# A change to a kernel

A Trainium2 kernel in raw Bass. Each change is traced through the code before it is run; then its result is given, and at the end why.

## The inputs

From the reference program:

~~~python
kernel_name = 'mk_vit_tower_postln_d4_tok_img768_r4_233254'
~~~

The reference program's inputs, by name, type and shape:

~~~text
x: float32 [32, 3, 84, 84]
L0_tok_offset_w: float32 [512, 3, 16, 16]
L0_tok_offset_b: float32 [512]
L0_tok_dconv_w: float32 [192, 3, 16, 16]
L0_tok_bn_gamma: float32 [192]
L0_tok_bn_beta: float32 [192]
L0_attn_Wq: float32 [192, 192]
L0_attn_Wkv: float32 [192, 192]
L0_attn_Wo_ctx: float32 [192, 192]
L0_attn_bo_ctx: float32 [192]
L0_attn_Wo_lat: float32 [192, 192]
L0_attn_bo_lat: float32 [192]
L0_attn_ln_g: float32 [16]
L0_attn_ln_b: float32 [16]
L0_ffn_Wg: float32 [192, 8]
L0_ffn_W1: float32 [8, 192, 1024]
L0_ffn_W2: float32 [8, 512, 192]
L1_attn_Wq: float32 [768, 192]
L1_attn_bq: float32 [768]
L1_attn_Wk: float32 [192, 192]
L1_attn_bk: float32 [192]
L1_attn_Wv: float32 [192, 192]
L1_attn_bv: float32 [192]
L1_attn_A: float32 [16, 16]
L1_attn_id_bias: float32 [48, 16]
L1_attn_sink_scalars: float32 [48, 1, 1]
L1_attn_v_nulls: float32 [4, 192]
L1_attn_Wo: float32 [4, 192, 192]
L1_attn_bo: float32 [4, 192]
L1_ffn_Wg: float32 [8, 192]
L1_ffn_bg: float32 [8]
L1_ffn_Wqkv: float32 [576, 192]
L1_ffn_bqkv: float32 [576]
L1_ffn_Wproj: float32 [192, 192]
L1_ffn_bproj: float32 [192]
L1_ffn_A: float32 [8, 16, 192]
L1_ffn_ba: float32 [8, 16]
L1_ffn_Bm: float32 [8, 576, 16]
L1_ffn_bb: float32 [8, 576]
L2_attn_qkv_w: float32 [576, 192]
L2_attn_proj_w: float32 [192, 192]
L2_attn_proj_b: float32 [192]
L2_ffn_gate_weight: float32 [16, 192]
L2_ffn_Wg: float32 [16, 768, 192]
L2_ffn_Wu: float32 [16, 768, 192]
L2_ffn_Wd: float32 [16, 192, 768]
L2_ffn_Ws_g: float32 [384, 192]
L2_ffn_Ws_u: float32 [384, 192]
L2_ffn_Ws_d: float32 [192, 384]
L3_attn_Wq: float32 [192, 192]
L3_attn_bq: float32 [192]
L3_attn_Wk: float32 [192, 192]
L3_attn_bk: float32 [192]
L3_attn_Wv: float32 [192, 192]
L3_attn_bv: float32 [192]
L3_attn_Wp: float32 [192, 192]
L3_attn_bp: float32 [192]
L3_ffn_W_qkv: float32 [576, 192]
L3_ffn_b_qkv: float32 [576]
L3_ffn_W_gate: float32 [8, 192]
L3_ffn_b_gate: float32 [8]
L3_ffn_A: float32 [8, 16, 192]
L3_ffn_B_lora: float32 [8, 576, 16]
L3_ffn_W_proj: float32 [192, 192]
L3_ffn_b_proj: float32 [192]
~~~

## The kernel

This version passes the check below. Parts that the changes do not touch are left out, as marked.

~~~python
from contextlib import ExitStack, contextmanager
import numpy as np
import concourse.bass as bass
from concourse import mybir
F32 = mybir.dt.float32
U32 = mybir.dt.uint32
TO_INTEGER = 1.5 * 2 ** 23
ALU = mybir.AluOpType
ACT = mybir.ActivationFunctionType
AX_X = mybir.AxisListType.X
IMAGES, TOKENS, DIM = 32, 25, 192
HEADS, HEAD_DIM = 12, 16
QUAD = 32
IMG_PER_TILE = 4
P = QUAD * IMG_PER_TILE
TILES = IMAGES // IMG_PER_TILE
# ... lines 17 to 50 left out
    def sem(self, name):
        s = self.nc.alloc_semaphore(name=self.prefix + name)
        self.sems.append(s)
        return s
# ... lines 55 to 68 left out
        def _(pool):
            nc.gpsimd.memset(tw.identity[:], 0.0).then_inc(zeroed, 1)
            nc.gpsimd.memset(tw.eps[:], LN_EPS)
            nc.gpsimd.memset(tw.minus_half[:], -0.5)
            pool.wait_ge(zeroed, 1)
            nc.gpsimd.affine_select(out=tw.identity[:], in_=tw.identity[:], compare_op=ALU.not_equal, fill=1.0,
                                    base=0, pattern=[[-1, P]], channel_multiplier=1).then_inc(ready, 1)
            pool.wait_ge(ready, 1)
class TokenNorm:
    def __init__(self, tw, name):
        self.tw = tw
        self.counted, self.aggregated, self.logged, self.rooted = (tw.sem(name + x) for x in ("_norm_counted", "_norm_aggregated", "_norm_logged", "_norm_rooted"))
    def count(self, dve, t):
        tw = self.tw
        tw.nc.vector.bn_stats(tw.moments[:, t, :], tw.y[:, t, :]).then_inc(self.counted, 1)
        if t:
            dve.wait_ge(self.counted, t)
            tw.nc.vector.bn_aggr(tw.mean_var[:, t - 1, :], tw.moments[:, t - 1, :]).then_inc(self.aggregated, 1)
    def end_count(self, dve):
        tw = self.tw
        dve.wait_ge(self.counted, TILES)
        tw.nc.vector.bn_aggr(tw.mean_var[:, TILES - 1, :], tw.moments[:, TILES - 1, :]).then_inc(self.aggregated, 1)
        dve.wait_ge(self.aggregated, TILES)
    def root(self, act):
        self.tw.nc.scalar.preload_act_table_set("natural_log_exp_and_others")
        self.root_part(act, 0, TILES)
        act.wait_ge(self.rooted, TILES)
    def root_part(self, act, first, end):
        tw = self.tw
        act.wait_ge(self.aggregated, end)
        tw.nc.scalar.activation(tw.rstd[:, first:end], tw.mean_var[:, first:end, 1:2], ACT.Ln, bias=tw.eps[:]).then_inc(self.logged, end - first)
        act.wait_ge(self.logged, end)
        tw.nc.scalar.activation(tw.rstd[:, first:end], tw.rstd[:, first:end], ACT.Exp, scale=-0.5).then_inc(self.rooted, end - first)
class JoinedFront:
    def __init__(self, tw, name, m, wg, experts, norm_of, turn_banks, logit_bank, pair):
        self.tw, self.m, self.wg, self.experts, self.norm_of, self.pair = tw, m, wg, experts, norm_of, pair
        self.ps_hT = [bank[0:HALF, 0:HALVES * P] for bank in turn_banks]
        self.logits = logit_bank[:, 0:TILES * experts].rearrange("p (t e) -> p t e", t=TILES)
        self.normed, self.hT_in_psum, self.hT_ready, self.gated, self.logits_ready, self.counted = (
            tw.sem(name + "_front_" + x) for x in ("normed", "hT_in_psum", "hT_ready", "gated", "logits_ready", "counted"))
    def count_down(self, pool):
        if self.pair:
            self.tw.nc.gpsimd.iota(self.m.countdown[:], [[-1, 8]], base=8, channel_multiplier=0, allow_small_or_imprecise_dtypes=True).then_inc(self.counted, 1)
    def norm(self, dve, t):
        tw = self.tw
        dve.wait_ge(self.norm_of.rooted, t + 1)
        tw.nc.vector.tensor_scalar(self.m.h[:, t, :], tw.y[:, t, :], tw.mean[:, t], tw.rstd[:, t, :], ALU.subtract, ALU.mult).then_inc(self.normed, 1)
    def turn(self, pe, t):
        pe.wait_ge(self.normed, t + 1)
        if t >= 2:
            pe.wait_ge(self.hT_ready, t - 1)
        for k in range(HALVES):
            mm = self.tw.nc.tensor.transpose(self.ps_hT[t % 2][:, k * P:(k + 1) * P], self.m.h[:, t, k * HALF:(k + 1) * HALF], self.tw.identity[:])
        mm.then_inc(self.hT_in_psum, 1)
    def copy(self, eng, copy, t):
        eng.wait_ge(self.hT_in_psum, t + 1)
        copy(self.m.hT[0:HALF, :, t, :], self.ps_hT[t % 2].rearrange("q (k n) -> q k n", n=P)).then_inc(self.hT_ready, 1)
    def gate(self, pe, t):
        pe.wait_ge(self.hT_ready, t + 1)
        for k in range(HALVES):
            mm = self.tw.nc.tensor.matmul(self.logits[:, t, :], self.m.hT[0:HALF, k, t, :], self.wg[:, k, 0:self.experts], start=(k == 0), stop=(k == 1))
        mm.then_inc(self.gated, 1)
    def finish(self, dve):
        dve.wait_ge(self.gated, TILES)
        self.tw.nc.vector.tensor_copy(self.m.logits[:, :, 0:self.experts], self.logits).then_inc(self.logits_ready, 1)
        dve.wait_ge(self.logits_ready, 1)
        if self.pair:
            dve.wait_ge(self.counted, 1)
def rope_attention(tw, name, w, fetch):
    nc = tw.nc
    norm_of = TokenNorm(tw, name)
    PAIRS = TILES // 2
    IMAGES_2 = 2 * IMG_PER_TILE
    PAIR_TOKENS = IMAGES_2 * TOKENS
    WIDE = 4 * (HEAD_DIM + 1)
    CONTEXT = TOKENS + (TOKENS - LATENT)
    KINDS = (slice(0, CONTEXT), slice(CONTEXT, TOKENS))
    FIRST_Q, FIRST_K, LAST = 0, 1, 2
    scale = HEAD_DIM ** -0.5
# ... lines 148 to 153 stand in the diff
    v_in_psum, v_squared, v_summed, v_logged, v_inverse, v_spread, v_ready = (tw.sem(name + x) for x in ("_v_in_psum", "_v_squared", "_v_summed", "_v_logged", "_v_inverse", "_v_spread", "_v_ready"))
    scores_in_psum, masked, row_max, shifted, probs_ready = (tw.sem(name + x) for x in ("_scores_in_psum", "_masked", "_row_max", "_shifted", "_probs"))
    pT_in_psum, pT_ready = tw.sem(name + "_pT_in_psum"), tw.sem(name + "_pT_ready")
    out_in_psum, inv_ready, out_ready = tw.sem(name + "_out_in_psum"), tw.sem(name + "_inv_ready"), tw.sem(name + "_out_ready")
    outT_in_psum, outT_ready = tw.sem(name + "_outT_in_psum"), tw.sem(name + "_outT_ready")
    y_in_psum, y_ready = tw.sem(name + "_y_in_psum"), tw.sem(name + "_y_ready")
    with ExitStack() as ctx:
        def sb(nm, shape):
            return ctx.enter_context(nc.sbuf_tensor(name + nm, shape, F32))
        def pb(nm, shape):
            return ctx.enter_context(nc.psum_tensor(name + nm, shape, F32))
        hT = sb("hT", [P, 2, HALVES, 2, P])
        parts = sb("parts", [P, 2, 3, 2, PAIR_TOKENS])
        kr = sb("kr", [P, 2, 2, IMAGES_2, QUAD])
        qT = sb("qT", [P, 2, 2, IMAGES_2, QUAD])
        kd = sb("kd", [P, 2, 2, IMAGES_2, 4, QUAD])
        v_square = sb("v_square", [P, IMG_PER_TILE * GROUPS * HEAD_DIM])
        v_rstd = sb("v_rstd", [P, 2, IMG_PER_TILE * GROUPS])
        v_rstd_wide = sb("v_rstd_wide", [P, 2, IMG_PER_TILE * GROUPS, 4])
        v_heads = sb("v_heads", [P, 4, IMG_PER_TILE, GROUPS, 4, HEAD_DIM + 1])
        probs = sb("probs", [P, 2, GROUPS, 4, QUAD])
        pT = sb("pT", [P, 2, GROUPS, P])
        top = sb("top", [P, 2, HEADS])
        inv_sum = sb("inv_sum", [P, 2, HEADS])
        out = sb("out", [P, 2, DIM])
        outT = sb("outT", [P, 2, 2, HALVES, IMG_PER_TILE, QUAD])
        bank_v = [pb("bank_v0", [P, 512]), pb("bank_v1", [P, 512])]
        bank_a, bank_b = pb("bank_a", [P, 512]), pb("bank_b", [P, 512])
        bank_s, bank_t, bank_o = pb("bank_s", [P, 2, 512]), pb("bank_t", [P, 512]), pb("bank_o", [P, 512])
        v_cols = IMG_PER_TILE * GROUPS * HEAD_DIM
        ps_v = [bank[:, 0:v_cols].rearrange("p (x d) -> p x d", d=HEAD_DIM) for bank in bank_v]
        ps_hT = bank_a[0:HALF, 0:2 * P]
        group_cols = 4 * TOKENS
        score_at = [(0, 0), (1, 0), (0, group_cols)]
        ps_even = bank_s[:, 0, 0:2 * group_cols].rearrange("p (g a n) -> p g a n", g=2, n=TOKENS)
        ps_odd = bank_s[:, 1:2, 0:group_cols].rearrange("p g (a n) -> p g a n", n=TOKENS)
        ps_o = bank_o[:, 0:GROUPS * WIDE].rearrange("p (h d) -> p h d", d=HEAD_DIM + 1)
        ps_outT = bank_t[0:HALF, 0:HALVES * P]
        ps_y = bank_o[:, 0:DIM]
        ps_bias = bank_o[HALF:HALF + 1, 0:2 * DIM]
        bank_of = {FIRST_K: bank_b, LAST: bank_a, FIRST_Q: bank_b}
        def by_image(x):
            return x.rearrange("p (i n) -> p i n", n=TOKENS)
        block = ctx.enter_context(nc.Block())
        block.sync(fetch)
        @block.tensor
        def _(pe):
            def turn_tokens(t):
                if t:
                    pe.wait_ge(hT_ready, t)
                if t >= 2:
                    pe.wait_ge(turned[LAST], t // 2)
                for k in range(HALVES):
                    mm = nc.tensor.transpose(ps_hT[:, k * P:(k + 1) * P], tw.y[:, t, k * HALF:(k + 1) * HALF], tw.identity[:])
                mm.then_inc(hT_in_psum, 1)
            def project(f, b):
                pe.wait_ge(hT_ready, 2 * f + 2)
                if not f:
                    pe.wait_ge(tokens_cleared, 1)
                if b == FIRST_Q:
                    pe.wait_ge(turned[FIRST_K], f + 1)
                elif f:
                    pe.wait_ge(turned[FIRST_Q if b == FIRST_K else LAST], f)
                for turn in range(2):
                    for k in range(HALVES):
                        tokens = hT[:, f % 2, k].rearrange("q z (j n) -> q (z j) n", n=QUAD)[:, :, 0:TOKENS]
                        mm = nc.tensor.matmul(bank_of[b][:, turn * PAIR_TOKENS:(turn + 1) * PAIR_TOKENS], w["qk"][:, k, b, turn, :], tokens,
                                              start=(k == 0), stop=(k == 1))
                mm.then_inc(in_psum[b], 1)
            def project_values(t):
                f, z = t // 2, t % 2
                pe.wait_ge(k_wide, f + 1)
                pe.wait_ge(k_ready, f + 1)
                if t >= 2:
# ... lines 228 to 238 stand in the diff
                pe.wait_ge(rotated[FIRST_Q], f + 1)
                pe.wait_ge(k_wide, f + 1)
                pe.wait_ge(k_ready, f + 1)
                if t:
                    pe.wait_ge(masked, 2 * t)
                for g in range(GROUPS):
                    rows = slice(half, P) if g == 1 else slice(0, half)
                    bank, at = score_at[g]
                    for j in range(IMG_PER_TILE):
                        mm = nc.tensor.matmul(bank_s[QUAD * j:QUAD * (j + 1), bank, at:at + group_cols], qT[rows, f % 2, g // 2, z * IMG_PER_TILE + j, :],
                                              kd[rows, f % 2, g // 2, z * IMG_PER_TILE + j, :, 0:TOKENS], start=True, stop=True)
                mm.then_inc(scores_in_psum, 1)
            def turn_probs(t):
                pe.wait_ge(probs_ready, t + 1)
                if t >= 2:
                    pe.wait_ge(outT_ready, t - 1)
                for g in range(GROUPS):
                    mm = nc.tensor.transpose(bank_t[:, g * P:(g + 1) * P], probs[:, t % 2, g].rearrange("p a n -> p (a n)"), tw.identity[:])
                mm.then_inc(pT_in_psum, 1)
            def mix_values(t):
                pe.wait_ge(pT_ready, t + 1)
                pe.wait_ge(v_ready, t + 1)
                if t >= 2:
                    pe.wait_ge(y_ready, t - 1)
                elif not t:
                    pe.wait_ge(folded, 2)
                for g in range(GROUPS):
                    for j in range(IMG_PER_TILE):
                        at = slice(QUAD * j, QUAD * (j + 1))
                        mm = nc.tensor.matmul(bank_o[at, g * WIDE:(g + 1) * WIDE], pT[:, t % 2, g, at], v_heads[:, t % 4, j, g, :, :], start=True, stop=True)
                mm.then_inc(out_in_psum, 1)
            def turn_out(t):
                pe.wait_ge(out_ready, t + 1)
                pe.wait_ge(pT_ready, min(t + 2, TILES))
                if t:
                    pe.wait_ge(outT_ready, t)
                for k in range(HALVES):
                    mm = nc.tensor.transpose(ps_outT[:, k * P:(k + 1) * P], out[:, t % 2, k * HALF:(k + 1) * HALF], tw.identity[:])
                mm.then_inc(outT_in_psum, 1)
            def project_out(t):
                pe.wait_ge(outT_ready, t + 1)
                pe.wait_ge(out_ready, min(t + 2, TILES))
                if t:
                    pe.wait_ge(y_ready, t)
                else:
                    pe.wait_ge(scaled_out, 2)
                for c in range(2):
                    for k in range(HALVES):
                        mm = nc.tensor.matmul(ps_y, outT[:, t % 2, c, k].rearrange("q j n -> q (j n)"), w["proj"][:, c, k, :],
                                              start=(c == 0 and k == 0), stop=(c == 1 and k == 1))
                mm.then_inc(y_in_psum, 1)
            turn_tokens(0)
            turn_tokens(1)
            for i in range(-2, TILES + 2):
                f, z = i // 2 + 1, i % 2
                ahead = f < PAIRS
                if 0 <= i < TILES:
                    score(i)
                if 1 <= i <= TILES:
                    turn_probs(i - 1)
                if ahead and z == 0:
                    project(f, FIRST_K)
                    project(f, LAST)
                if 1 <= i <= TILES:
                    mix_values(i - 1)
                if ahead and z == 0:
                    project(f, FIRST_Q)
                if i >= 2:
                    turn_out(i - 2)
                if i == -2:
                    for c in range(2):
                        for k in range(HALVES):
                            mm = nc.tensor.matmul(ps_bias[:, c * DIM:(c + 1) * DIM], w["shift"][:], w["proj"][0:HALF, c, k, :], start=(k == 0), stop=(k == 1))
                    mm.then_inc(folded, 1)
                if f + 1 < PAIRS:
                    turn_tokens(2 * f + 2 + z)
                if 0 <= i + 1 < TILES:
                    project_values(i + 1)
# ... lines 317 to 319 left out
        def _(dve):
            nc.vector.memset(hT[HALF:P], 0.0).then_inc(tokens_cleared, 1)
            nc.vector.memset(qT[:, :, :, :, TOKENS:QUAD], 0.0)
            nc.vector.memset(kd[:, :, :, :, :, TOKENS:QUAD].rearrange("p z b i a n -> p (z b i a) n"), 0.0).then_inc(ends_cleared, 1)
# ... lines 324 to 352 left out
            def shift(t):
                dve.wait_ge(scores_in_psum, t + 1)
                dve.wait_ge(probs_cleared, 1)
# ... lines 356 to 380 left out
            def fold_norm():
                dve.wait_ge(folded, 1)
                bias = w["proj"][HALF:HALF + 1, :, 0, :]
                nc.vector.tensor_tensor(bias, bias, ps_bias.rearrange("q (c n) -> q c n", c=2), ALU.add).then_inc(folded, 1)
                rows = w["proj"][0:HALF].rearrange("q c k n -> q (c k n)")
                nc.vector.tensor_scalar(rows, rows, w["gain"][:], None, ALU.mult).then_inc(scaled_out, 2)
            for i in range(-2, TILES + 2):
                f, z = i // 2 + 1, i % 2
                ahead = f < PAIRS
                if 0 <= i < TILES:
                    sum_values(i)
                    shift(i)
                if ahead and z == 0:
                    turn(f, FIRST_K)
                    turn(f, LAST)
                if 1 <= i <= TILES:
                    divide(i - 1)
                if ahead and z == 0:
                    turn(f, FIRST_Q)
                if 0 <= i < TILES:
                    store_values(i)
                if i == -1:
                    fold_norm()
                if i >= 2:
                    add_residual(i - 2)
            norm_of.end_count(dve)
        @block.scalar
        def _(act):
            def store_tokens(t):
                act.wait_ge(hT_in_psum, t + 1)
                f, z = t // 2, t % 2
                if f >= 2:
                    act.wait_ge(in_psum[FIRST_Q], f - 1)
                nc.scalar.copy(hT[0:HALF, f % 2, :, z, :], ps_hT.rearrange("q (k n) -> q k n", n=P)).then_inc(hT_ready, 1)
            def square_values(t):
                act.wait_ge(v_in_psum, t + 1)
                if t:
                    act.wait_ge(v_summed, t)
                nc.scalar.activation(v_square[:], bank_v[t % 2][:, 0:v_cols], ACT.Square).then_inc(v_squared, 1)
            def invert_values(t):
                act.wait_ge(v_summed, t + 1)
                nc.scalar.activation(v_rstd[:, t % 2, :], v_rstd[:, t % 2, :], ACT.Ln, scale=1.0 / HEAD_DIM, bias=tw.eps[:]).then_inc(v_logged, 1)
                act.wait_ge(v_logged, t + 1)
                nc.scalar.activation(v_rstd[:, t % 2, :], v_rstd[:, t % 2, :], ACT.Exp, scale=-0.5).then_inc(v_inverse, 1)
            def exponent(t):
                act.wait_ge(shifted, t + 1)
                x = probs[:, t % 2, :, :, 0:TOKENS].rearrange("p g a n -> p (g a) n")
                nc.scalar.activation(x, x, ACT.Exp, scale=scale).then_inc(probs_ready, 1)
            def store_probs(t):
                act.wait_ge(pT_in_psum, t + 1)
                if t >= 2:
                    act.wait_ge(out_in_psum, t - 1)
                nc.scalar.copy(pT[:, t % 2].rearrange("p g n -> p (g n)"), bank_t[:, 0:GROUPS * P]).then_inc(pT_ready, 1)
            def store_out(t):
                act.wait_ge(outT_in_psum, t + 1)
                act.wait_ge(ones_ready, 1)
                if t >= 2:
                    act.wait_ge(y_in_psum, t - 1)
                for c, kind in enumerate(KINDS):
                    last = nc.scalar.copy(outT[0:HALF, t % 2, c, :, :, kind], ps_outT.rearrange("q (k j n) -> q k j n", k=HALVES, n=QUAD)[:, :, :, kind])
                last.then_inc(outT_ready, 1)
            nc.scalar.preload_act_table_set("natural_log_exp_and_others")
            store_tokens(0)
            store_tokens(1)
            for i in range(-2, TILES + 2):
                f, z = i // 2 + 1, i % 2
                if 0 <= i < TILES:
                    square_values(i)
                if 1 <= i <= TILES:
                    store_probs(i - 1)
                if 0 <= i < TILES:
                    invert_values(i)
                    exponent(i)
                if i >= 2:
                    store_out(i - 2)
                if f + 1 < PAIRS:
                    store_tokens(2 * f + 2 + z)
            norm_of.root(act)
        @block.gpsimd
# ... lines 460 to 465 stand in the diff
            everything, low, high = slice(0, P), slice(0, half), slice(half, P)
            for f in range(PAIRS):
                pool.wait_ge(turned[FIRST_K], f + 1)
                if f >= 2:
                    pool.wait_ge(scores_in_psum, 2 * f - 2)
                    pool.wait_ge(v_in_psum, 2 * f - 2)
                add(everything, kr, f, FIRST_K).then_inc(rotated[FIRST_K], 1)
                pool.wait_ge(turned[LAST], f + 1)
                pool.wait_ge(rotated[FIRST_K], f + 1)
                add(high, kr, f, LAST).then_inc(rotated[LAST], 1)
                pool.wait_ge(rotated[LAST], f + 1)
                shape = [half, IMAGES_2, 4, TOKENS]
                nc.gpsimd.tensor_tensor(kd[0:half, f % 2, 1, :, :, 0:TOKENS], kr[half:P, f % 2, 1, :, 0:TOKENS].unsqueeze(2).to_broadcast(shape),
                                        w["head_mask"][half:P, :].unsqueeze(1).unsqueeze(3).to_broadcast(shape), ALU.mult).then_inc(k_ready, 1)
                pool.wait_ge(k_ready, f + 1)
                shape = [P, IMAGES_2, 4, TOKENS]
                nc.gpsimd.tensor_tensor(kd[:, f % 2, 0, :, :, 0:TOKENS], kr[:, f % 2, 0, :, 0:TOKENS].unsqueeze(2).to_broadcast(shape),
                                        w["head_mask"][:].unsqueeze(1).unsqueeze(3).to_broadcast(shape), ALU.mult).then_inc(k_wide, 1)
                pool.wait_ge(k_wide, f + 1)
                add(low, qT, f, LAST).then_inc(last_q_rotated, 1)
                pool.wait_ge(last_q_rotated, f + 1)
                pool.wait_ge(turned[FIRST_Q], f + 1)
                add(everything, qT, f, FIRST_Q).then_inc(rotated[FIRST_Q], 1)
                pool.wait_ge(rotated[FIRST_Q], f + 1)
def attention(tw, name, kind, w, given=None, following=None):
    nc = tw.nc
    norm_of = TokenNorm(tw, name)
    PAIRS = TILES // 2
    PAIR_TOKENS = 2 * IMG_PER_TILE * TOKENS
    WIDE = 4 * (HEAD_DIM + 1)
    scale = HEAD_DIM ** -0.5
    adapted, unit = kind == "adapted", kind == "unit"
    ROWS = (HALF + 1, w["rows"]) if adapted else (P, P)
    normed, hT_in_psum, hT_ready = tw.sem(name + "_normed"), tw.sem(name + "_hT_in_psum"), tw.sem(name + "_hT_ready")
    ends_cleared = tw.sem(name + "_ends_cleared")
    ones_ready = tw.sem(name + "_ones")
    mix_cleared, q_cleared, v_cleared, probs_cleared = (tw.sem(name + x) for x in ("_mix_cleared", "_q_cleared", "_v_cleared", "_probs_cleared"))
    down_in_psum, mix_ready = tw.sem(name + "_down_in_psum"), tw.sem(name + "_mix_ready")
    a_in_psum, b_in_psum = tw.sem(name + "_a_in_psum"), tw.sem(name + "_b_in_psum")
    squared, sums_in_psum, logged, inverse = (tw.sem(name + x) for x in ("_squared", "_sums_in_psum", "_logged", "_inverse"))
    q_ready, k_first, k_scaled, k_ready, k_wide = (tw.sem(name + x) for x in ("_q_ready", "_k_first", "_k_scaled", "_k_ready", "_k_wide"))
    v_in_psum, v_act, v_dve = tw.sem(name + "_v_in_psum"), tw.sem(name + "_v_act"), tw.sem(name + "_v_dve")
    scores_in_psum, row_max, shifted, probs_ready = (tw.sem(name + x) for x in ("_scores_in_psum", "_row_max", "_shifted", "_probs"))
    pT_in_psum, pT_ready = tw.sem(name + "_pT_in_psum"), tw.sem(name + "_pT_ready")
    out_in_psum, inv_ready, out_ready = tw.sem(name + "_out_in_psum"), tw.sem(name + "_inv_ready"), tw.sem(name + "_out_ready")
    outT_in_psum, outT_ready = tw.sem(name + "_outT_in_psum"), tw.sem(name + "_outT_ready")
    y_in_psum, y_ready = tw.sem(name + "_y_in_psum"), tw.sem(name + "_y_ready")
    with ExitStack() as ctx:
        def sb(nm, shape):
            return ctx.enter_context(nc.sbuf_tensor(name + nm, shape, F32))
        def pb(nm, shape):
            return ctx.enter_context(nc.psum_tensor(name + nm, shape, F32))
        if adapted:
            mixT = sb("mixT", [P, 2, 2 * IMG_PER_TILE, QUAD])
        else:
            h = sb("h", [P, TILES, DIM])
            hT = sb("hT", [P, 2, HALVES, 2, P])
        if unit:
            square = sb("square", [P, 2, 3, PAIR_TOKENS])
            inv_std = sb("inv_std", [P, 2, 3, PAIR_TOKENS])
            k_unit = sb("k_unit", [P, 2, 2, PAIR_TOKENS])
        qT = sb("qT", [P, 2, 2, 2 * IMG_PER_TILE, QUAD])
        kd = sb("kd", [P, 2, 2, 2 * IMG_PER_TILE, 4, TOKENS])
        v_heads = sb("v_heads", [P, 4, IMG_PER_TILE, GROUPS, 4, HEAD_DIM + 1])
        probs = sb("probs", [P, 2, GROUPS, 4, QUAD])
        pT = sb("pT", [P, 2, GROUPS, P])
        top = sb("top", [P, 2, HEADS])
        inv_sum = sb("inv_sum", [P, 2, HEADS])
        out = sb("out", [P, 2, DIM])
        outT = sb("outT", [P, 2, HALVES, P])
        bank_h, bank_a, bank_b = pb("bank_h", [P, 512]), pb("bank_a", [P, 512]), pb("bank_b", [P, 512])
        bank_s, bank_t, bank_o = pb("bank_s", [P, GROUPS, 512]), pb("bank_t", [P, 512]), pb("bank_o", [P, 512])
        ps_v = bank_h[:, 0:IMG_PER_TILE * GROUPS * (HEAD_DIM + 1)].rearrange("p (x d) -> p x d", d=HEAD_DIM + 1)
        ps_s = bank_s[:, :, 0:4 * TOKENS].rearrange("p g (a n) -> p g a n", n=TOKENS)
        ps_o = bank_o[:, 0:GROUPS * WIDE].rearrange("p (h d) -> p h d", d=HEAD_DIM + 1)
        ps_outT = bank_t[0:HALF, 0:HALVES * P]
        ps_y = bank_o[:, 0:DIM]
        half = P // 2
        ps_q = (bank_a[:, 0:PAIR_TOKENS], bank_a[0:half, PAIR_TOKENS:2 * PAIR_TOKENS])
# ... lines 545 to 559 left out
        def _(pe):
# ... lines 561 to 622 left out
            def score(t):
# ... lines 624 to 630 left out
                for g in range(GROUPS):
                    rows = slice(half, P) if g == 1 else slice(0, half)
                    for j in range(IMG_PER_TILE):
                        mm = nc.tensor.matmul(bank_s[QUAD * j:QUAD * (j + 1), g, 0:4 * TOKENS], qT[rows, f % 2, g // 2, z * IMG_PER_TILE + j, :],
                                              kd[rows, f % 2, g // 2, z * IMG_PER_TILE + j, :, :], start=True, stop=True)
# ... lines 636 to 724 left out
        def _(dve):
# ... lines 726 to 744 left out
            def diagonal(rows, f, c, src):
                shape = [rows.stop - rows.start, 2 * IMG_PER_TILE, 4, TOKENS]
                return nc.vector.tensor_tensor(kd[0:shape[0], f % 2, c], by_image(src).unsqueeze(2).to_broadcast(shape),
# ... lines 748 to 767 left out
            def store_values(t):
# ... lines 769 to 772 left out
                for a in (2, 3):
                    rows = slice(QUAD * a, QUAD * a + TOKENS)
                    last = nc.vector.tensor_copy(v_heads[rows, t % 4, :, :, a, :].rearrange("p j g d -> p (j g) d"), ps_v[rows])
                last.then_inc(v_dve, 1)
            def shift(t):
                dve.wait_ge(scores_in_psum, t + 1)
                dve.wait_ge(probs_cleared, 1 if adapted else 2)
# ... lines 780 to 832 left out
        def _(act):
# ... lines 834 to 866 left out
            def store_values(t):
# ... lines 868 to 871 left out
                for a in (0, 1):
                    rows = slice(QUAD * a, QUAD * a + TOKENS)
                    last = nc.scalar.copy(v_heads[rows, t % 4, :, :, a, :].rearrange("p j g d -> p (j g) d"), ps_v[rows])
                last.then_inc(v_act, 1)
# ... lines 876 to 929 left out
        def _(pool):
# ... lines 931 to 936 left out
            nc.gpsimd.memset(probs[:], 0.0).then_inc(probs_cleared, 1)
            if not adapted:
                nc.gpsimd.memset(top[:], 0.0).then_inc(probs_cleared, 1)
            def store_keys(f):
# ... lines 941 to 944 left out
                nc.gpsimd.tensor_tensor(kd[:, f % 2, 0], by_image(k_unit[:, f % 2, 0]).unsqueeze(2).to_broadcast(shape),
# ... lines 946 to 953 left out
class BranchQueries:
# ... lines 955 to 958 left out
        self.tw, self.w = tw, w
# ... lines 960 to 987 left out
    def copy(self, act, banks):
        act.wait_ge(self.cleared, 1)
        for gp in range(self.PREP):
            act.wait_ge(self.in_psum, gp + 1)
            for k in range(HALVES):
# ... lines 993 to 995 left out
                last = self.tw.nc.scalar.copy(dst, src.unsqueeze(2).to_broadcast([rows, 8, 2, HEAD_DIM]))
            last.then_inc(self.copied, 1)
# ... lines 998 to 1017 left out
def branch_attention(tw, name, w, queries, following):
# ... lines 1019 to 1040 left out
    with ExitStack() as ctx:
# ... lines 1042 to 1223 left out
        def _(dve):
# ... lines 1225 to 1266 left out
            def store_values(t):
# ... lines 1268 to 1271 left out
                for a in (2, 3):
                    rows = slice(QUAD * a, QUAD * a + TOKENS)
                    last = nc.vector.tensor_copy(v_heads[rows, t % 4, :, :, a, :].rearrange("p j g d -> p (j g) d"), ps_v[rows])
                last.then_inc(v_dve, 1)
# ... lines 1276 to 1355 left out
        def _(act):
# ... lines 1357 to 1362 left out
            def store_values(t):
# ... lines 1364 to 1367 left out
                for a in (0, 1):
                    rows = slice(QUAD * a, QUAD * a + TOKENS)
                    last = nc.scalar.copy(v_heads[rows, t % 4, :, :, a, :].rearrange("p j g d -> p (j g) d"), ps_v[rows])
                last.then_inc(v_act, 1)
# ... lines 1372 to 1383 left out
            def store_out(t):
# ... lines 1385 to 1388 left out
                for i in range(2):
                    last = nc.scalar.copy(outT[0:HALF, t % 2, :, :, 2 * i:2 * i + 2, 0:TOKENS].rearrange("q k c j n -> q (k c) j n"),
                                          bank_o[0:HALF, i, 0:4 * QUERIES].rearrange("q (x j n) -> q x j n", j=2, n=TOKENS))
                last.then_inc(outT_ready, 1)
# ... lines 1393 to 1441 left out
GRID = 5
# ... lines 1443 to 1584 left out
def sample(tw, k, w):
# ... lines 1586 to 1594 left out
    with tw.scratch():
# ... lines 1596 to 1602 left out
        with nc.psum_tensor("ps_rows", [P, 2, KHALVES, 512], F32) as ps, nc.psum_tensor("ps_places", [P, 2, 2 * 512], F32) as ps_places:
# ... lines 1604 to 1632 left out
            with nc.Block() as block:
# ... lines 1634 to 1728 left out
                def _(pool):
# ... lines 1730 to 1733 left out
                    for i, ho, t, p in steps:
# ... lines 1735 to 1737 left out
                        for h in range(KHALVES):
                            own = k.rel_x[:, h, i * STEP_TOKENS:(i + 1) * STEP_TOKENS].rearrange("q (g j) -> q g j", j=IMG_PER_TILE)
                            last = nc.gpsimd.tensor_tensor(hat_x[:, p, h * GRID * IMG_PER_TILE:(h + 1) * GRID * IMG_PER_TILE, :].rearrange("q (g j) x -> q g j x", j=IMG_PER_TILE),
                                                           own.unsqueeze(3).to_broadcast(shape), w["column"][:].unsqueeze(1).unsqueeze(1).to_broadcast(shape), ALU.subtract)
                        last.then_inc(s["hat_x_sub"], 1)
# ... lines 1743 to 1746 left out
                    def far_step(i, q, t, p, wy, wx):
# ... lines 1748 to 1756 left out
                        for h in range(KHALVES):
                            last = nc.gpsimd.tensor_tensor(hat_x[:, p, h * GRID * IMG_PER_TILE:(h + 1) * GRID * IMG_PER_TILE, :].rearrange("q (g j) x -> q g j x", j=IMG_PER_TILE),
                                                           own(k.rel_x[:, h]).unsqueeze(3).to_broadcast(shape), w["cover_x"][:, wx, :].unsqueeze(1).unsqueeze(1).to_broadcast(shape), ALU.subtract)
                        last.then_inc(f["hat_x_sub"], 1)
# ... lines 1761 to 1922 left out
def front(tw, m, name, wg, experts, pair=True, fetch=None, centre=None):
    nc = tw.nc
    s = {k: tw.sem("front_" + k) for k in "normed centred hT_in_psum hT_ready gated logits_ready".split()}
    with nc.psum_tensor(name + "ps_hT", [HALF, 2, 512], F32) as ps_hT, \
# ... lines 1927 to 1931 left out
        def _(dve):
# ... lines 1933 to 1935 left out
            if centre is not None:
                mean, weights = centre
# ... lines 1938 to 1987 left out
        self.cand = sb("cand", [P, TILES, 8])
        self.best = sb("best", [P, 2, TILES, 1])
        self.first = sb("first", [P, TILES, 1])
        self.total = sb("total", [P, TILES, 1])
        self.chosen = sb("chosen", [P, TILES, 2, 8])
        self.countdown = sb("countdown", [P, 8])
        self.const = sem("countdown_ready")
class MoeBuffers(PairBuffers):
    def __init__(self, tw, sem):
        super().__init__(tw, sem)
        self.combine = tw.sb("combine", [P, TILES, 8])
        self.spread = tw.sb("spread", [P, TILES, P])
class Chain:
    def __init__(self, eng, m):
        self.eng, self.m = eng, m
    def __call__(self, ins):
        ins.then_inc(self.m.step, 1)
        self.m.steps += 1
        self.eng.wait_ge(self.m.step, self.m.steps)
def pick_two(nc, m, after, scores):
    shape = [P, TILES, 8]
    for k in range(2):
        x = scores if k == 0 else m.rest
        after(nc.vector.tensor_reduce(m.best[:, k], x[:, :, 0:8], AX_X, ALU.max))
        after(nc.vector.tensor_tensor(m.cand[:], x[:, :, 0:8], m.best[:, k].to_broadcast(shape), ALU.is_equal))
        after(nc.vector.tensor_tensor(m.cand[:], m.cand[:], m.countdown[:].unsqueeze(1).to_broadcast(shape), ALU.mult))
        after(nc.vector.tensor_reduce(m.first[:], m.cand[:], AX_X, ALU.max))
        after(nc.vector.tensor_tensor(m.chosen[:, :, k, :], m.cand[:], m.first[:].to_broadcast(shape), ALU.is_equal))
        if k == 0:
            after(nc.vector.scalar_tensor_tensor(out=m.rest[:], in0=m.chosen[:, :, 0, :], scalar=-1e30,
                                                 in1=x[:, :, 0:8], op0=ALU.mult, op1=ALU.add))
def lora_gate(tw, m, name, bg, fetch=None):
    nc = tw.nc
    shape = [P, TILES, 8]
    shifted, exped = tw.sem(name + "_gate_shifted"), tw.sem(name + "_gate_exped")
    with nc.Block() as block:
        if fetch is not None:
            block.sync(fetch)
        @block.vector
        def _(dve):
            after = Chain(dve, m)
            after(nc.vector.tensor_tensor(m.logits[:, :, 0:8], m.logits[:, :, 0:8], bg[:].unsqueeze(1).to_broadcast(shape), ALU.add))
            after(nc.vector.tensor_reduce(m.first[:], m.logits[:, :, 0:8], AX_X, ALU.max))
            nc.vector.tensor_tensor(m.score[:], m.logits[:, :, 0:8], m.first[:].to_broadcast(shape), ALU.subtract).then_inc(shifted, 1)
            dve.wait_ge(exped, 1)
            after(nc.vector.tensor_reduce(m.total[:], m.score[:], AX_X, ALU.add))
            after(nc.vector.reciprocal(m.total[:], m.total[:]))
            after(nc.vector.tensor_tensor(m.score[:], m.score[:], m.total[:].to_broadcast(shape), ALU.mult))
            pick_two(nc, m, after, m.score)
            after(nc.vector.tensor_tensor(m.cand[:], m.chosen[:, :, 0, :], m.chosen[:, :, 1, :], ALU.add))
            after(nc.vector.scalar_tensor_tensor(out=m.combine[:], in0=m.cand[:], scalar=2.0, in1=m.score[:],
                                                 op0=ALU.mult, op1=ALU.mult))
        @block.scalar
        def _(act):
            act.wait_ge(shifted, 1)
            nc.scalar.activation(m.score[:], m.score[:], ACT.Exp).then_inc(exped, 1)
def spread_gate(tw, m, name, biased, centre=None):
    nc = tw.nc
    expanded, turned, centred = tw.sem(name + "_expanded"), tw.sem(name + "_turned"), tw.sem(name + "_centred")
    RANK = P // 8
    with nc.sbuf_tensor(name + "_wide", [P, TILES, 8, RANK], F32) as wide, nc.psum_tensor(name + "_ps_spread", [P, 2, 512], F32) as ps, \
            nc.psum_tensor(name + "_ps_rows", [8, 2, 512], F32) as ps_rows, nc.Block() as block:
        @block.vector
        def _(dve):
            nc.vector.tensor_copy(wide[:], m.combine[:].unsqueeze(3).to_broadcast([P, TILES, 8, RANK])).then_inc(expanded, 1)
            nc.vector.memset(m.hT[HALF:HALF + 1, 0], 1.0)
            if centre is not None:
                mean, weights = centre
                by_head = weights[0:HALF].rearrange("q k (h d) -> q (k h) d", d=HEAD_DIM)
                nc.vector.tensor_reduce(mean[:], by_head, AX_X, ALU.add).then_inc(centred, 1)
                dve.wait_ge(centred, 1)
                nc.vector.tensor_scalar(mean[:], mean[:], 1.0 / HEAD_DIM, None, ALU.mult).then_inc(centred, 1)
                dve.wait_ge(centred, 2)
                nc.vector.tensor_tensor(by_head, by_head, mean[:].unsqueeze(2).to_broadcast([HALF, HALVES * 2 * HEADS, HEAD_DIM]), ALU.subtract).then_inc(centred, 1)
                dve.wait_ge(centred, 3)
            dve.wait_ge(turned, 1)
            nc.vector.tensor_copy(m.spread[:, 0:4, :].rearrange("p t n -> p (t n)"), ps[:, 0, :])
        @block.tensor
        def _(pe):
# ... lines 2067 to 2073 stand in the diff
        def _(act):
            act.wait_ge(turned, 1)
            nc.scalar.copy(m.spread[:, 4:8, :].rearrange("p t n -> p (t n)"), ps[:, 1, :])
            if biased:
                nc.scalar.copy(m.hT[HALF:HALF + 8, 1].rearrange("q t n -> q (t n)"), ps_rows[:].rearrange("q b n -> q (b n)"))
class PairLists:
    def __init__(self, tw, capacity):
        nc = tw.nc
        scope = tw.scope.enter_context
        dram = lambda nm, shape: nc.dram_tensor(tw.prefix + nm, shape, F32, kind="Internal").ap()
        self.h_rows, self.first_rows, self.second_rows = (dram(nm, (TILES * P, DIM)) for nm in ("h_rows", "first_rows", "second_rows"))
        self.ranks = dram("ranks", (16, IMAGES * TOKENS))
        self.index = scope(nc.sbuf_tensor(tw.prefix + "pair_index", [capacity, 8, 2], U32))
        self.slot = tw.sb("pair_slot", [P, 1])
        self.zeros = tw.sb("pair_zeros", [P, DIM])
        self.x = tw.sb("pair_x", [P, 8, 2, DIM])
        self.chosen_rows, self.ones, self.rank = (tw.sb("pair_" + nm, [16, IMAGES * TOKENS]) for nm in ("chosen_rows", "ones", "rank"))
        self.h_saved, self.cleared, self.constants, self.rank_saved = (tw.sem("pair_" + nm) for nm in ("h_saved", "cleared", "constants", "rank_saved"))
def choose_pair(tw, m, name, lists):
    nc = tw.nc
    shifted, exped = tw.sem(name + "_pair_shifted"), tw.sem(name + "_pair_exped")
    turned, picked, ranked = tw.sem(name + "_turned"), tw.sem(name + "_picked"), tw.sem(name + "_ranked")
    weighed = tw.sem(name + "_weighed")
    with nc.psum_tensor(name + "ps_rows", [P, 2, 512], F32) as ps, nc.Block() as block:
        @block.sync
        def _(sp):
            sp.dma_start(lists.h_rows.rearrange("(t p) n -> p t n", p=P), m.h[:]).then_inc(lists.h_saved, 16)
            sp.wait_ge(lists.constants, 1)
            for rows in (lists.first_rows, lists.second_rows):
                sp.dma_start(rows.rearrange("(t p) n -> p t n", p=P), lists.zeros[:].unsqueeze(1).to_broadcast([P, TILES, DIM])).then_inc(lists.cleared, 16)
            sp.wait_ge(ranked, 1)
            sp.dma_start(lists.ranks, lists.rank[:]).then_inc(lists.rank_saved, 16)
        @block.gpsimd
        def _(pool):
            nc.gpsimd.memset(lists.zeros[:], 0.0).then_inc(lists.constants, 1)
            nc.gpsimd.memset(lists.ones[:], 1.0).then_inc(lists.constants, 1)
            nc.gpsimd.memset(lists.x[:], 0.0).then_inc(lists.constants, 1)
            nc.gpsimd.iota(lists.slot[:], [[0, 1]], base=0, channel_multiplier=1, allow_small_or_imprecise_dtypes=True).then_inc(lists.constants, 1)
        @block.vector
        def _(dve):
            after = Chain(dve, m)
            pick_two(nc, m, after, m.logits)
            nc.vector.tensor_tensor(m.first[:], m.best[:, 1], m.best[:, 0], ALU.subtract).then_inc(shifted, 1)
            dve.wait_ge(turned, 1)
            dve.wait_ge(lists.constants, 4)
            for c in range(2):
                half = slice(IMAGES // 2 * TOKENS * c, IMAGES // 2 * TOKENS * (c + 1))
                after(nc.vector.tensor_copy(lists.chosen_rows[:, half].rearrange("r (i n) -> r i n", n=TOKENS),
                                            ps[0:16, c, 0:4 * P].rearrange("r (i n) -> r i n", n=QUAD)[:, :, 0:TOKENS]))
            nc.vector.tensor_tensor_scan(lists.rank[:], lists.ones[:], lists.chosen_rows[:], 0.0, ALU.mult, ALU.add).then_inc(ranked, 1)
            dve.wait_ge(exped, 1)
            after(nc.vector.tensor_scalar(m.total[:], m.first[:], 1.0, None, ALU.add))
            after(nc.vector.reciprocal(m.total[:], m.total[:]))
            nc.vector.tensor_tensor(m.first[:], m.first[:], m.total[:], ALU.mult).then_inc(weighed, 1)
            dve.wait_ge(weighed, 1)
        @block.scalar
        def _(act):
            act.wait_ge(shifted, 1)
            nc.scalar.activation(m.first[:], m.first[:], ACT.Exp).then_inc(exped, 1)
        @block.tensor
        def _(pe):
            pe.wait_ge(shifted, 1)
            for t in range(TILES):
                mm = nc.tensor.transpose(ps[0:16, t // 4, (t % 4) * P:(t % 4 + 1) * P], m.chosen[:, t, :, :], tw.identity[:])
            mm.then_inc(turned, 1)
def experts_by_pair(tw, m, name, lists, weights, capacity, queries):
    nc = tw.nc
    norm_of = TokenNorm(tw, name)
    n_exp, hidden = weights.w_in.shape[0], weights.hidden
    ft = hidden // P
    fb, C, RING, AHEAD, NB = ft // 2, capacity, 3, 4, len(weights.win)
    names = "counted listed x_in_psum xT_ready up_in_psum silu gated down_in_psum down_ready first_added added".split()
    s = {k: tw.sem(name + "_" + k) for k in names}
    gathered = [tw.sem(f"{name}_gathered{e}") for e in range(n_exp)]
    ranks_loaded = [tw.sem(f"{name}_ranks_loaded{b}") for b in range(2)]
    scattered = [tw.sem(f"{name}_scattered{b}") for b in range(RING)]
    y_loaded = [tw.sem(f"{name}_y_loaded{c}") for c in range(4)]
    step = tw.sem(name + "_step")
    with ExitStack() as ctx:
# ... lines 2153 to 2623 left out
def build(nc, ins, out):
    with ExitStack() as ctx:
        tw = Tower(nc, ctx, ins)
# ... lines 2627 to 2688 left out
        rope = {"qk": weight("w_L0_attn_qk", ins["L0_attn_qk"], [P, HALVES, 3, 2, P], pending),
                "proj": weight("w_L0_attn_proj", ins["L0_attn_proj"], [P, 2, HALVES, DIM], pending),
                "cos_sin": weight("w_rope_cos_sin", ins["rope_cos_sin"], [P, 2, TOKENS], pending), "centre": weight("w_rope_centre", ins["rope_centre"], [P, 2 * HEAD_DIM], pending),
# ... lines 2692 to 2721 left out
        for i, l, extra in ((4, "L1_ffn", 8), (8, "L3_ffn", 0)):
# ... lines 2723 to 2725 left out
            def stage(tw, l=l, gate=gate, w=w, extra=extra):
                first = l == "L1_ffn"
                m = m4 if first else m8
                centre = (tw.sb("w_mean", [HALF, HALVES * 2 * HEADS]), w5["qk"]) if first else None
                lora_gate(tw, m, l, gate[1], fetch=(lambda sp: weights6.load(sp, range(3))) if first else None)
                spread_gate(tw, m, l, extra > 0, centre)
# ... lines 2732 to 2738 left out
        def stage_7(tw):
            attention(tw, "L3_attn", "biased", w7, following=(m8, moe_gates[8][0], 8, True))
# ... lines 2741 to 2776 left out
def layout(x):
# ... lines 2778 to 2801 left out
    at = lambda i, size: slice(MARGIN + size * i, MARGIN + size * (i + 1))
# ... lines 2803 to 2832 left out
    centre = np.zeros((2, 4, HEAD_DIM, 2, HEAD_DIM), np.float32)
    for g in range(2):
        centre[g, :, :, g] = np.eye(HEAD_DIM) - 1.0 / HEAD_DIM
    o["rope_centre"] = centre.reshape(P, 2 * HEAD_DIM)
# ... lines 2837 to 2851 left out
    def value_slots(x, last):
        x = x[..., 2 * DIM:].reshape(-1, GROUPS, 4, HEAD_DIM).transpose(0, 2, 1, 3)
        return np.concatenate([x, np.full(x.shape[:3] + (1,), last, x.dtype)], 3).reshape(len(x), -1)
# ... lines 2855 to 2876 left out
        at = slice(TOKENS, TOKENS + BRANCHES)
# ... lines 2878 to 2882 left out
    half = HEAD_DIM // 2
# ... lines 2884 to 2938 left out
~~~

## The check

Each version is built for the chip and then run in the instruction-level simulator with its race detector on. The run must end, and the outputs must be finite and agree with the reference within bounds. A version can fail by a data race, a semaphore race, a deadlock, NaN or inf, wrong values, a read of memory that it has not written, or a refusal by the build. The simulator fills memory that was never written with NaN and refuses most reads of bytes that still belong to an earlier tile. The race detector takes semaphore waits and drains, with what follows from them, as order. Queue order serves between TensorE's matmuls and transposes, except in the row-tile case below; on another engine it does not order a compute instruction's write after an earlier compute instruction's read, whatever the distance. It also counts as data races, when nothing orders them, two engines on one PSUM bank and 32-partition quadrant, reads included; two matmuls from different row tiles of one tiling mode into one bank and quadrant; and two Pool instructions in which different Q7 cores both read or both write the same 16 partitions, the cores being counted from each operand's start partition. A wait on an engine's compute instruction covers its earlier compute instructions. Most reads of SBUF or PSUM bytes last written under another tensor's name are refused, padding included.

## Change 1, to the kernel above

~~~diff
--- before.py
+++ after.py
@@ -148,6 +148,7 @@
     half = P // 2
     folded, scaled_out, ones_ready = tw.sem(name + "_folded"), tw.sem(name + "_scaled_out"), tw.sem(name + "_ones")
     tokens_cleared, ends_cleared, probs_cleared, out_cleared = (tw.sem(name + x) for x in ("_tokens_cleared", "_ends_cleared", "_probs_cleared", "_out_cleared"))
+    rest_cleared = tw.sem(name + "_rest_cleared")
     hT_in_psum, hT_ready = tw.sem(name + "_hT_in_psum"), tw.sem(name + "_hT_ready")
     in_psum, turned, rotated = ([tw.sem(f"{name}_{x}{b}") for b in range(3)] for x in ("in_psum", "turned", "rotated"))
     last_q_rotated, k_wide, k_ready = tw.sem(name + "_last_q_rotated"), tw.sem(name + "_k_wide"), tw.sem(name + "_k_ready")
@@ -228,11 +229,12 @@
                     pe.wait_ge(v_ready, t - 1)
                 else:
                     pe.wait_ge(ends_cleared, 1)
+                    pe.wait_ge(rest_cleared, 1)
                 for j in range(IMG_PER_TILE):
                     first, last = (kd[:, f % 2, block, z * IMG_PER_TILE + j].rearrange("q a n -> q (a n)") for block in range(2))
                     to = ps_v[t % 2][:, GROUPS * j:GROUPS * (j + 1), :].rearrange("n g d -> n (g d)")
                     nc.tensor.matmul(to[:, 0:2 * HEAD_DIM], first, w["centre"][:, 0:2 * HEAD_DIM], start=True, stop=True)
-                    mm = nc.tensor.matmul(to[:, 2 * HEAD_DIM:], last[0:half], w["centre"][0:half, 0:HEAD_DIM], start=True, stop=True)
+                    mm = nc.tensor.matmul(to[:, 2 * HEAD_DIM:], last, w["centre"][:, 0:HEAD_DIM], start=True, stop=True)
                 mm.then_inc(v_in_psum, 1)
             def score(t):
                 f, z = t // 2, t % 2
@@ -460,6 +462,11 @@
         def _(pool):
             nc.gpsimd.memset(outT[:], 0.0).then_inc(out_cleared, 1)
             nc.gpsimd.memset(probs[:, :, :, :, TOKENS:QUAD].rearrange("p z g a n -> p (z g a) n"), 0.0).then_inc(probs_cleared, 1)
+            pool.wait_ge(probs_cleared, 1)
+            for z in range(2):
+                last = nc.gpsimd.memset(kd[half:P, z, 1, :, :, 0:TOKENS].rearrange("p i a n -> p (i a) n"), 0.0)
+            last.then_inc(rest_cleared, 1)
+            pool.wait_ge(rest_cleared, 1)
             def add(rows, to, f, b):
                 p = parts[rows, f % 2, b]
                 return nc.gpsimd.tensor_tensor(to[rows, f % 2, b // 2, :, 0:TOKENS], by_image(p[:, 0, :]), by_image(p[:, 1, :]), ALU.add)
@@ -2067,7 +2074,8 @@
             pe.wait_ge(expanded, 1)
             for t in range(TILES):
                 mm = nc.tensor.transpose(ps[:, t // 4, t % 4 * P:(t % 4 + 1) * P], wide[:, t].rearrange("p e r -> p (e r)"), tw.identity[:])
-                if biased:
+            if biased:
+                for t in range(TILES):
                     mm = nc.tensor.transpose(ps_rows[:, t // 4, t % 4 * P:(t % 4 + 1) * P], m.combine[:, t, :], tw.identity[:])
             mm.then_inc(turned, 1)
         @block.scalar
~~~

### Trace

1. Hunks in order.
 - Hunk 1 adds the semaphore `rest_cleared`.
 - Hunk 2, `project_values`: the branch for t below 2 also waits `rest_cleared` >= 1. The second matmul takes all 128 rows of `kd` block 1 and of `w["centre"]`, columns 0:16, instead of rows 0:64.
 - Hunk 3, Pool: a wait on `probs_cleared`, two memsets of `kd[64:128, z, 1, :, :, 0:25]`, one increment, one wait.
 - Hunk 4, `spread_gate`: the transposes into `ps_rows` move from the shared loop into a loop of their own.

2. Semaphore. `rest_cleared` gets one increment, from `last.then_inc(rest_cleared, 1)` at z=1. PE and Pool wait for 1. No other increment carries that name, so no wait can be met by a different one. The increment depends only on Pool's own `probs_cleared`, which Pool raises just before. Pool waits for nothing from PE ahead of it, so no cycle arises.

3. Who writes the newly read bytes of `kd`, rows 64:128, block 1? `k_ready` writes only `kd[0:half, f % 2, 1, ...]`, and `k_wide` writes only block 0. Columns 0:25 come from the new memset, z=0 and z=1. Columns 25:32 come from the vector memset `kd[:, :, :, :, :, TOKENS:QUAD]`, which spans all partitions, both slots and both blocks. Each of the 8 images and 4 head copies is covered, so all 128 stationary columns per image are written under the name `kd`.

4. Are those writes ordered before the PE read? At t=0, f=0, PE waits `k_wide` 1, `k_ready` 1, `ends_cleared` 1 and `rest_cleared` 1. The increment sits on the z=1 memset, and a wait on it covers the engine's earlier compute instructions, so slot 0 is in as well. At t=2 (f=1, slot 1) and t=7 (f=3, slot 1) the branch waits only `v_ready`, but PE passed both clear waits at t=0. Nothing rewrites the upper rows later, so the zeros remain.

5. Values. `centre[g, :, :, g]` fills column block g for row group g only. Rows 64:128 are g=1, so their columns 0:16 are zero. The extra terms are 0 * 0, finite, and add nothing to the product of rows 0:64. `first` already reads all of `centre` over 128 rows, so its upper rows are loaded.

6. Matmul legality. The stationary operand is [128, 128] and the moving operand [128, 16]. The output is 16 fp32 columns of `ps_v[t % 2]`, starting at 2 * HEAD_DIM inside each 48-column image block. Operands share start partition 0. Both matmuls now use the full row height, so no different row tiles meet in that bank. Each is a lone start-and-stop group on disjoint columns. The Trainium skill's PSUM page says `first_mm` clears bits, not data, so `first`'s result survives.

7. Pool cores. The memsets start at partition 64, so counting cores from the start gives core 0 partitions 64-79, while `memset(probs...)` from partition 0 gives them to core 4. Could these two writes be unordered? `pool.wait_ge(probs_cleared, 1)` stands between them and also covers the earlier `outT` memset. The two new memsets share one mapping. The next Pool instruction, `add(everything, kr, ...)`, follows `pool.wait_ge(rest_cleared, 1)`. Both changes of mapping are closed.

8. Does the Pool memset overlap the vector memset of `kd`? Columns 0:25 against 25:32 of each 32: disjoint bytes. The pattern "p i a n -> p (i a) n" merges strides 128 (count 8) and 32 (count 4), which is regular. It gives [64, 32, 25], an ordinary SBUF output.

9. Other waiters on `probs_cleared`: vector's `shift` waits for 1, the count unchanged. The `kd` score reads for g=2 take rows 0:64, untouched by the memset. Pool starts its adds slightly later, yet every consumer waits on counts and not on time.

10. `spread_gate`. Unbiased: eight transposes into `ps`, the last one increments `turned`. Biased: t=0..7 into `ps`, then t=0..7 into `ps_rows`, with `mm` the transpose of t=7 into bank 1. Scalar and vector wait `turned` >= 1, which covers all sixteen. `m.combine` was finished in the previous block by a `Chain` step that waits on itself. For t=3 the destination is bank 0 columns 384:512, for t=4 bank 1 columns 0:128, as before. Same results, same single increment.

11. The riskiest new access is PE's read of `kd` rows 64:128, block 1. It is closed by `pe.wait_ge(rest_cleared, 1)` together with `pe.wait_ge(ends_cleared, 1)`, and on Pool's side by the waits around the memsets. No fault was found in the printed lines; the forecast is a pass.

Verdict before the run: it passes the check (chance of passing: 93 in 100).

### Result

The version passed the check.

## Why change 1 passed

A near version failed with a data race:

~~~text
RaceCondition: Serialization hazard (Pool instruction with Q7 core 0 writing SBUF partitions 64-79 then Pool instruction with Q7 core 4 writing SBUF partitions 64-79): the earlier instruction is Pool instruction #139 and engine Pool is only synchronized with Pool instructions through #137 when the current instruction issues; two Q7 cores both reading, or both writing, the same 16 SBUF partitions at the same time can corrupt data and hang the Pool engine (seen on trn2 hardware). Make the Pool engine wait for the earlier instruction's completion before it issues the current one.
Earlier instruction:
[cut]
~~~

From that version to this one:

~~~diff
--- before.py
+++ after.py
@@ -467,4 +467,5 @@
                 last = nc.gpsimd.memset(kd[half:P, z, 1, :, :, 0:TOKENS].rearrange("p i a n -> p (i a) n"), 0.0)
             last.then_inc(rest_cleared, 1)
+            pool.wait_ge(rest_cleared, 1)
             def add(rows, to, f, b):
                 p = parts[rows, f % 2, b]
~~~

The place most easily broken is Pool's change of core mapping around the new memsets. `nc.gpsimd.memset(kd[half:P, z, 1, ...])` starts at partition 64, so core 0 writes partitions 64-79. `memset(probs...)` before it and `add(everything, kr, f, FIRST_K)` after it start at partition 0, which gives 64-79 to core 4. The check counts two different cores writing the same 16 partitions as a race, even with disjoint bytes.

`pool.wait_ge(probs_cleared, 1)` closes the entry and `pool.wait_ge(rest_cleared, 1)` after the increment closes the exit. The near version lacks only the latter. Its message names a core 0 write of 64-79, #139, then a core 4 write of 64-79, with Pool synchronized only through #137. The pair is likely the z=1 memset and the first `add`: `turned[FIRST_K]` does not wait on those memsets. The deciding rule is stated in the check and the message. The GPSIMD page supports it by saying that consecutive Pool instructions are no barrier between cores.

The widened PE read holds as well. The two Pool memsets fill columns 0:25 of `kd` rows 64:128, block 1, and the Vector memset fills 25:32. PE waits for both through `rest_cleared` and `ends_cleared`. Rows 64:128 of `w["centre"]`, columns 0:16, are zero, so the product is unchanged.

The trace in hindsight. The forecast was right. Step 7 decided it: it counted cores from the start partition, found the mapping changing both into and out of the new memsets, and closed each with its own wait. Steps 3 to 5 closed the other risk, uninitialised or nonzero rows in the full-height matmul. The recount agrees: 25 plus 7 columns, 8 images, 4 head copies, 128 stationary columns. The pass settles, in the simulator, that the zero rows are written and ordered before the read; the near run shows that the exit wait is needed. A run on the chip: not run.

To carry over. When a Pool instruction with a nonzero start partition is added, compare its core-to-partition mapping with the Pool instructions before and after it, not only the nearest, and check that a completion wait that covers the earlier one, or an explicit drain, stands between it and each one where different cores both read or both write the same 16 partitions, even if the bytes are disjoint.
